# Semaphores that count the row stores of the aggregation blocks in the adjacency residual network

A Trainium2 kernel in raw Bass, reviewed for correctness before it was run.

## The reference

~~~python
import numpy as np
import jax
import jax.numpy as jnp
def _softmax(x, axis=-1):
    return jax.nn.softmax(x, axis=axis)
def _gelu(x):
    return jax.nn.gelu(x, approximate=True)
def _silu(x):
    return jax.nn.silu(x)
def _sigmoid(x):
    return jax.nn.sigmoid(x)
def _layernorm(x, axis=-1, eps=1e-05):
    m = jnp.mean(x, axis=axis, keepdims=True)
    v = jnp.var(x, axis=axis, keepdims=True)
    return (x - m) / jnp.sqrt(v + eps)
def _scatter_add(tgt, idx, src, axis=0):
    return tgt.at[idx].add(src)
def _segment_sum(src, seg, n):
    return jax.ops.segment_sum(src, seg, n)
kernel_name = 'mk_adj_resnorm_d4_adj_r2_622e81'
def setup_inputs(seed: int=0):
    np.random.seed(seed)
    _w = jnp.asarray
    def _rec_inputs():
        import jax
        import jax.numpy as jnp
        _gk = jax.random.key(seed)
        x = -0.0002928 + 1 * jax.random.normal(jax.random.fold_in(_gk, 1), (2048, 256), jnp.float32)
        _a = jax.random.bernoulli(jax.random.fold_in(_gk, 2), 0.000976562, (2048, 2048))
        _af = _a.astype(jnp.float32)
        adj = _af
        return (x, adj)
    x, adj = _rec_inputs()
    def _L0_gnn_setup():
        import jax, jax.numpy as jnp
        import numpy as np
        N = 4096
        D = 256
        L = 2
        NEG_SLOPE = 0.01
        def _gat_layer(x, W, adj):
            proj = x @ W
            Wh, Ws = jnp.split(proj, 2, axis=-1)
            scores = Wh @ Ws.T
            a = jax.nn.softmax(scores, axis=-1) * adj
            out = a @ Wh
            out = out + x
            return jax.nn.leaky_relu(out, NEG_SLOPE)
        key = jax.random.key(seed)
        k1, k2, k3 = jax.random.split(key, 3)
        inputs = jax.random.normal(k1, (N, D), dtype=jnp.float32)
        adj = jax.random.randint(k2, (N, N), 0, 2).astype(jnp.float32)
        W_stack = jax.random.normal(k3, (L, D, 2 * D), dtype=jnp.float32) * (1.0 / np.sqrt(D))
        return {'inputs': inputs, 'adj': adj, 'W_stack': W_stack}
    _L0_gnn_all = _L0_gnn_setup()
    _L0_gnn_in = {k: v for k, v in _L0_gnn_all.items() if k in ('W_stack',)}
    del _L0_gnn_all
    def _L1_gnn_setup():
        import jax, jax.numpy as jnp
        import numpy as np
        N = 4096
        DIN = 256
        DOUT = 256
        key = jax.random.key(seed)
        k1, k2, k3 = jax.random.split(key, 3)
        H_in = jax.random.normal(k1, (N, DIN), dtype=jnp.float32)
        u = jax.random.uniform(k2, (N, N), dtype=jnp.float32)
        upper = (u < 0.005).astype(jnp.float32)
        upper = jnp.triu(upper, k=1)
        A = upper + upper.T
        limit = np.sqrt(6.0 / (DIN + DOUT)).astype(np.float32)
        W = jax.random.uniform(k3, (DIN, DOUT), dtype=jnp.float32, minval=-limit, maxval=limit)
        return {'H_in': H_in, 'A': A, 'W': W}
    _L1_gnn_all = _L1_gnn_setup()
    _L1_gnn_in = {k: v for k, v in _L1_gnn_all.items() if k in ('W',)}
    del _L1_gnn_all
    def _L2_gnn_setup():
        import jax, jax.numpy as jnp
        import numpy as np
        N = 8192
        F_IN = 256
        F_OUT = 256
        key = jax.random.key(seed)
        k = jax.random.split(key, 6)
        h = jax.random.normal(k[0], (N, F_IN), dtype=jnp.float32)
        adj = jax.random.uniform(k[1], (N, N), dtype=jnp.float32)
        W_neigh = jax.random.normal(k[2], (F_OUT, F_IN), dtype=jnp.float32) * (1.0 / np.sqrt(F_IN))
        b_neigh = jax.random.normal(k[3], (F_OUT,), dtype=jnp.float32) * 0.01
        W_self = jax.random.normal(k[4], (F_OUT, F_IN), dtype=jnp.float32) * (1.0 / np.sqrt(F_IN))
        b_self = jax.random.normal(k[5], (F_OUT,), dtype=jnp.float32) * 0.01
        return {'h': h, 'adj': adj, 'W_neigh': W_neigh, 'b_neigh': b_neigh, 'W_self': W_self, 'b_self': b_self}
    _L2_gnn_all = _L2_gnn_setup()
    _L2_gnn_in = {k: v for k, v in _L2_gnn_all.items() if k in ('W_neigh', 'b_neigh', 'W_self', 'b_self')}
    del _L2_gnn_all
    def _L3_gnn_setup():
        import jax, jax.numpy as jnp
        import numpy as np
        N, NFEAT, NHID = (5000, 256, 128)
        key = jax.random.key(seed)
        k_x, k_adj, k_w1, k_b1, k_w2, k_b2 = jax.random.split(key, 6)
        x = jax.random.normal(k_x, (N, NFEAT), dtype=jnp.float32)
        adj = jax.random.uniform(k_adj, (N, N), dtype=jnp.float32)
        s1 = 1.0 / np.sqrt(NHID)
        s2 = 1.0 / np.sqrt(NFEAT)
        W1 = jax.random.uniform(k_w1, (NFEAT, NHID), minval=-s1, maxval=s1, dtype=jnp.float32)
        b1 = jax.random.uniform(k_b1, (NHID,), minval=-s1, maxval=s1, dtype=jnp.float32)
        W2 = jax.random.uniform(k_w2, (NHID, NFEAT), minval=-s2, maxval=s2, dtype=jnp.float32)
        b2 = jax.random.uniform(k_b2, (NFEAT,), minval=-s2, maxval=s2, dtype=jnp.float32)
        return {'x': x, 'adj': adj, 'W1': W1, 'b1': b1, 'W2': W2, 'b2': b2}
    _L3_gnn_all = _L3_gnn_setup()
    _L3_gnn_in = {k: v for k, v in _L3_gnn_all.items() if k in ('W1', 'b1', 'W2', 'b2')}
    del _L3_gnn_all
    return {'x': x, 'adj': adj, 'L0_gnn_W_stack': _L0_gnn_in['W_stack'], 'L1_gnn_W': _L1_gnn_in['W'], 'L2_gnn_W_neigh': _L2_gnn_in['W_neigh'], 'L2_gnn_b_neigh': _L2_gnn_in['b_neigh'], 'L2_gnn_W_self': _L2_gnn_in['W_self'], 'L2_gnn_b_self': _L2_gnn_in['b_self'], 'L3_gnn_W1': _L3_gnn_in['W1'], 'L3_gnn_b1': _L3_gnn_in['b1'], 'L3_gnn_W2': _L3_gnn_in['W2'], 'L3_gnn_b2': _L3_gnn_in['b2']}
def reference(x, adj, L0_gnn_W_stack, L1_gnn_W, L2_gnn_W_neigh, L2_gnn_b_neigh, L2_gnn_W_self, L2_gnn_b_self, L3_gnn_W1, L3_gnn_b1, L3_gnn_W2, L3_gnn_b2):
    import jax
    import jax.numpy as jnp
    def _L0_gnn_ref(inputs, adj, W_stack):
        import jax, jax.numpy as jnp
        import numpy as np
        N = 4096
        D = 256
        L = 2
        NEG_SLOPE = 0.01
        def _gat_layer(x, W, adj):
            proj = x @ W
            Wh, Ws = jnp.split(proj, 2, axis=-1)
            scores = Wh @ Ws.T
            a = jax.nn.softmax(scores, axis=-1) * adj
            out = a @ Wh
            out = out + x
            return jax.nn.leaky_relu(out, NEG_SLOPE)
        x = inputs
        for l in range(W_stack.shape[0]):
            x = _gat_layer(x, W_stack[l], adj)
        return x
    def _L1_gnn_ref(H_in, A, W):
        import jax, jax.numpy as jnp
        import numpy as np
        N = 4096
        DIN = 256
        DOUT = 256
        A_ = A + jnp.eye(A.shape[0], dtype=A.dtype)
        d_inv_sqrt = jax.lax.rsqrt(A_.sum(axis=1))
        A_norm = A_ * d_inv_sqrt[:, None] * d_inv_sqrt[None, :]
        H_out = jnp.matmul(jnp.matmul(A_norm, H_in), W)
        return jax.nn.relu(H_out)
    def _L2_gnn_ref(h, adj, W_neigh, b_neigh, W_self, b_self):
        import jax, jax.numpy as jnp
        import numpy as np
        N = 8192
        F_IN = 256
        F_OUT = 256
        deg = jnp.sum(adj, axis=1, keepdims=True) + 1e-05
        adj_norm = adj / deg
        h_neigh = adj_norm @ h
        out = h_neigh @ W_neigh.T + b_neigh + h @ W_self.T + b_self
        return jax.nn.relu(out)
    def _L3_gnn_ref(x, adj, W1, b1, W2, b2):
        import jax, jax.numpy as jnp
        import numpy as np
        N, NFEAT, NHID = (5000, 256, 128)
        h = jax.nn.relu(adj @ (x @ W1) + b1)
        out = adj @ (h @ W2) + b2
        return out
    x = _layernorm(x + _L0_gnn_ref(x, adj, L0_gnn_W_stack), axis=-1)
    x = _layernorm(x + _L1_gnn_ref(x, adj, L1_gnn_W), axis=-1)
    x = _layernorm(x + _L2_gnn_ref(x, adj, L2_gnn_W_neigh, L2_gnn_b_neigh, L2_gnn_W_self, L2_gnn_b_self), axis=-1)
    x = _layernorm(x + _L3_gnn_ref(x, adj, L3_gnn_W1, L3_gnn_b1, L3_gnn_W2, L3_gnn_b2), axis=-1)
    return x
_drawn_inputs = setup_inputs
def setup_inputs(seed=0):
    import zlib
    import numpy as np
    out = dict(_drawn_inputs(seed))
    spreads = {}
    factors = {'L0_gnn_W_stack': 4.859, 'L2_gnn_b_neigh': 8.0, 'L2_gnn_b_self': 8.0}
    for name, (base, spread) in spreads.items():
        noise = np.random.default_rng([zlib.crc32(name.encode()), seed]).standard_normal(out[name].shape)
        drawn = base * np.exp(spread * noise) if base else spread * noise
        out[name] = jnp.asarray(drawn.astype(out[name].dtype))
    for name, factor in factors.items():
        out[name] = (out[name] * factor).astype(out[name].dtype)
    return out
~~~

## The kernel before

This version deadlocked:

~~~text
DeadlockException: Deadlock detected!
simulate(): machine quiescent with 9 timeline(s) still parked — deadlock:
  core 0 I-11635: parked on SemWait { wait: SyncWait { sync_type: semaphore, id: 240, ant_name: Some("block3_sums_hi"), wait_mode: sem_ge_imm, wait_value: Some(2), wait_reg: None }, receive_overhead_ns: 12 }
  core 0 I-13556: parked on SemWait { wait: SyncWait { sync_type: semaphore, id: 96, ant_name: Some("barrier_Pool_Activation_PE_DVE_SP_gather"), wait_mode: sem_ge_imm, wait_value: Some(4), wait_reg: None }, receive_overhead_ns: 8 }
  core 0 I-13597: parked on SemWait { wait: SyncWait { sync_type: semaphore, id: 212, ant_name: Some("agg_rows_ready"), wait_mode: sem_ge_reg, wait_value: None, wait_reg: Some("SP_tmp_701") }, receive_overhead_ns: 0 }
  core 0 I-4058: parked on SemWait { wait: SyncWait { sync_type: semaphore, id: 213, ant_name: Some("agg_rows_stored_0"), wait_mode: sem_ge_imm, wait_value: Some(272), wait_reg: None }, receive_overhead_ns: 8 }
  core 0 I-4060: parked on DeviceAcquire { device: Engine { engine: Activation, component: WAIT_STAGE }, role: OTHER, parts: DeviceParts { mask: 65535, mode: 0 } }
  core 0 I-4062: parked on DeviceAcquire { device: Engine { engine: Activation, component: WAIT_STAGE }, role: OTHER, parts: DeviceParts { mask: 65535, mode: 0 } }
  core 0 I-4064: parked on DeviceAcquire { device: Engine { engine: Activation, component: WAIT_STAGE }, role: OTHER, parts: DeviceParts { mask: 65535, mode: 0 } }
[cut]
~~~

Parts that the change does not touch are left out, as marked.

~~~python
from contextlib import ExitStack
import concourse.bass as bass
from concourse import mybir
F32 = mybir.dt.float32
F32R = mybir.dt.float32r
I32 = mybir.dt.int32
BF16 = mybir.dt.bfloat16
ALU = mybir.AluOpType
ACT = mybir.ActivationFunctionType
AX = mybir.AxisListType
P = 128
LN_EPS = 1e-5
DEG_EPS = 1e-5
SLOPE = 0.01
def before(b, u, n=1):
    for _ in range(n):
        b, u = (b, 0) if u else (b - 2, 1)
    return b, u
def inside(b, u, tiles):
    return not isinstance(b, int) or 0 <= b + u < tiles
def after(b, u):
    return (b + 2, 0) if u else (b, 1)
# ... lines 23 to 34 left out
def adjacency_resnet(nc, x, adj, w_gat, w_gcn, w_neigh, b_neigh, w_self, b_self, w1, b1, w2, b2, out):
    N, D = x.shape
    NT = N // P
    KT = D // P
    CH = 512
    NCH = N // CH
    TPC = CH // P
    LAYERS = w_gat.shape[0]
    AHEAD = NT // NCH
    RING = 4
    QUARTERS = 4
    PIECES = [(q * TPC, (q + 1) * TPC) for q in range(NCH - 1)] + [(NT - TPC, NT - 2), (NT - 2, NT)]
    HID = w1.shape[1]
# ... lines 48 to 51 left out
    xs_dram = nc.dram_tensor("features_scratch", (N, D), F32, kind="Internal").ap()
    rs_dram = nc.dram_tensor("self_term_scratch", (N, D), F32, kind="Internal").ap()
    a16_dram = nc.dram_tensor("adjacency_halves", (N, N), BF16, kind="Internal").ap()
# ... lines 55 to 58 left out
    with ctx:
        def sem(name):
            return ctx.enter_context(nc.semaphore(name))
        def sb(name, shape, dt=F32, scope=ctx):
            return scope.enter_context(nc.sbuf_tensor(name, shape, dt))
# ... lines 64 to 86 left out
        stats = [norms[:, u, 0:6] for u in range(2)]
        mvt = [norms[:, u, 6:8] for u in range(2)]
        mv = sb("mv", [P, NT, 2])
        sd = sb("sd", [P, NT])
        rstd = sb("rstd", [P, NT])
        bits = sb("bits", [P, NT])
        degp = sb("degree_parts", [P, 2, 2])
        lowbits = sb("lowbits", [P, 1])
        anylow = sb("anylow", [1, 1], I32)
        const = sb("constants", [P, 3])
        eps, one, spent = const[:, 0:1], const[:, 1:2], const[:, 2:3]
        row = sb("row_values", [P, 2, 2 * NCH + 3])
        mx = [row[:, u, 0:NCH] for u in range(2)]
        rs = [row[:, u, NCH:2 * NCH] for u in range(2)]
        nmax = [row[:, u, 2 * NCH:2 * NCH + 1] for u in range(2)]
        rsum = [row[:, u, 2 * NCH + 1:2 * NCH + 2] for u in range(2)]
        rinv = [row[:, u, 2 * NCH + 2:2 * NCH + 3] for u in range(2)]
        dsq = sb("dsq", [P, NT])
        rst = sb("rst", [P, D])
        weight = ExitStack()
        w1h = sb("w1h", [P, KT, D], F32R, weight)
        w1l = sb("w1l", [P, KT, D], F32R, weight)
        weight.close()
        rin = [sb(f"rin{u}", [P, D]) for u in range(2)]
        bout = sb("bout", [P, D])
        bhid = sb("bhid", [P, HID])
        part = sb("low_part", [P, KT * D * 2 - 3 * D - HID])
        gat = ExitStack()
        xtall_h = sb("xtall_h", [P, KT, N], F32R, gat)
        xtall_l = sb("xtall_l", [P, KT, N], F32R, gat)
        wg_h = sb("wg_h", [P, KT, 2 * D], F32R, gat)
        wg_l = sb("wg_l", [P, KT, 2 * D], F32R, gat)
        arow16 = sb("arow16", [P, N], BF16, gat)
        wst_h = sb("wst_h", [P, KT, N], F32R, gat)
        wst_l = sb("wst_l", [P, KT, N], F32R, gat)
        wht = sb("wht", [P, KT, N], F32, gat)
        whs_h = [sb(f"whs_h{u}", [P, KT, P], F32R, gat) for u in range(2)]
        whs_l = [sb(f"whs_l{u}", [P, KT, P], F32R, gat) for u in range(2)]
        val = sb("val", [P, NT, 2 * D], F32R, gat)
        prob = [sb(f"prob{u}", [P, N], F32, gat) for u in range(2)]
        arow = [sb(f"arow{u}", [P, N], F32, gat) for u in range(2)]
        stat = [sb(f"stationary{u}", [P, N], F32R, gat) for u in range(2)]
        ringh = [stat[0][:, c * CH:(c + 1) * CH] for c in range(NCH)]
        ringl = [stat[1][:, c * CH:(c + 1) * CH] for c in range(NCH)]
        wht_g = prob[0][:, KT * 2 * D:KT * (2 * D + CH)].rearrange("p (k n) -> p k n", k=KT)
        wg_raw = prob[0][:, 0:KT * 2 * D].rearrange("p (k n) -> p k n", k=KT)
        wn_raw = arow[0][:, 0:KT * D].rearrange("p (k n) -> p k n", k=KT)
        ws_raw = arow[0][:, KT * D:2 * KT * D].rearrange("p (k n) -> p k n", k=KT)
        w1_raw = arow[0][:, 2 * KT * D:3 * KT * D].rearrange("p (k n) -> p k n", k=KT)
        w3a_raw = arow[0][:, 3 * KT * D:3 * KT * D + KT * HID].rearrange("p (k n) -> p k n", k=KT)
        w3b_raw = arow[0][:, 3 * KT * D + KT * HID:3 * KT * D + KT * HID + D]
        bs_raw = arow[1][:, 0:D]
        gat.close()
        pm = sb("pm", [P, NT, 2 * D], F32R)
        quick = ExitStack()
        at16 = [sb(f"at16_{r}", [P, NT, P], BF16, quick) for r in range(RING)]
        adjr = sb("adjr", [P, NT, N], F32R, quick)
        quick.close()
        moved = ExitStack()
        pme = sb("pme", [P, NT, 2 * HID], F32R, moved)
        moved.close()
        across = ExitStack()
        fsum_h = sb("fsum_h", [P, N], F32R, across)
        fsum_l = sb("fsum_l", [P, N], F32R, across)
        across.close()
        slow = ExitStack()
        adjt = sb("adjt", [P, NT, N], F32, slow)
        turned = ExitStack()
        nat_all = sb("nat", [P, NCH, CH], F32, turned)
        nat = [nat_all[:, c, :] for c in range(NCH)]
        turned.close()
        gring = [sb(f"general_stationary{u}", [P, N], F32R, slow) for u in range(2)]
        gringh = [gring[0][:, c * CH:(c + 1) * CH] for c in range(NCH)]
        gringl = [gring[1][:, c * CH:(c + 1) * CH] for c in range(NCH)]
        slow.close()
        scores = ctx.enter_context(nc.psum_tensor("scores", [P, N], F32))
        tb = [ctx.enter_context(nc.psum_tensor(f"tb{i}", [P, CH], F32)) for i in range(2)]
        ob0 = ctx.enter_context(nc.psum_tensor("ob0", [P, CH], F32))
        xb0 = ctx.enter_context(nc.psum_tensor("xb0", [P, CH], F32))
        ob = [ob0, scores[:, 0:CH]]
        xb = [xb0, scores[:, CH:2 * CH]]
        jb = [scores[:, 2 * CH:3 * CH], scores[:, 3 * CH:4 * CH]]
        sums = [ob[0], ob[1], tb[0], tb[1]]
        BANKS = len(sums)
        GROUPS = [(0, 4), (4, 8), (8, 12), (12, 14), (14, 16)]
        fbank = sums + [xb[0]]
        pbank = jb + [xb[1]]
        LEAD = [0, 4, 8, 11, 13]
        passed = {e: sem(f"waits_passed_{e}") for e in ("sync", "gpsimd", "scalar", "vector")}
        s_id = sem("identity_ready")
        s_idr = sem("identity_r_ready")
        s_cst = sem("constants_ready")
        s_x = [sem(f"features_loaded_{g}") for g in range(NCH)]
        s_wraw = sem("weights_loaded")
        s_bias = sem("self_biases_loaded")
        s_bsum = sem("self_bias_sum_ready")
        s_wh = sem("weights_hi_ready")
        s_wl = sem("weights_lo_ready")
        s_w2t = sem("block2_weights_transposed")
        s_w2h = sem("block2_weights_hi_ready")
        s_w2l = sem("block2_weights_lo_ready")
        s_x0t = sem("input_transposed")
        s_x0h = sem("input_transposed_hi")
        s_x0l = sem("input_transposed_lo")
        s_wgraw = [sem(f"gat_weight_loaded_{l}") for l in range(LAYERS)]
        s_wgh = [sem(f"gat_weight_hi_{l}") for l in range(LAYERS)]
        s_wgl = [sem(f"gat_weight_lo_{l}") for l in range(LAYERS)]
        sems, counted = {}, {}
        def counter(name, total):
            if name not in sems:
                sems[name], counted[name] = sem(name), 0
            signal = Signal(sems[name], counted[name])
            counted[name] += total
            return signal
        class Gat:
            def __init__(self, l):
                def s(name, total):
                    return counter(f"gat_{name}", total)
                self.prod = s("projection_done", 4 * NCH + 1)
                self.staged = s("wht_staged", KT * NCH + 1)
                self.kept = s("wht_kept", NCH + 1)
                self.wsh = s("wst_hi", KT * NCH)
                self.wsl = s("wst_lo", KT * NCH + 1)
                self.vt = s("values_transposed", 2 * NCH)
                self.vh = s("values_hi", 2 * NCH)
                self.vl = s("values_lo", 2 * NCH + 1)
                self.adj = [s(f"adjacency_loaded_{u}", 8 * NT) for u in range(2)]
                self.xres = [s(f"residual_loaded_{u}", 8 * NT * (l == LAYERS - 1)) for u in range(2)]
                self.qh = s("query_hi", NT)
                self.q = s("query_ready", NT)
                self.sc = s("scores_ready", 4 * NT)
                self.mx = s("chunk_max", 4 * NT)
                self.nmax = s("row_max", NT)
                self.ex = s("exp_done", 4 * NT)
                self.msk = s("masked", 4 * NT)
                self.cast = s("adjacency_cast", 2 * NT * (l == 0))
                self.deg = s("degree_summed", NT * (l == 0))
                self.cmp = s("adjacency_compared", NT * (l == 0))
                self.tr = s("probs_transposed", 4 * NT)
                self.ah = s("probs_hi", 4 * NT)
                self.al = s("probs_lo", 4 * NT)
                self.av = s("values_summed", 4 * NT)
                self.rsum = s("row_sum", NT)
                self.rinv = s("row_sum_inverse", NT)
                self.tmp = s("lo_half_scaled", NT)
                self.z = s("attention_scaled", NT)
                self.zx = s("residual_added", NT)
                self.new = s("rows_ready", NT)
                self.rows = s("rows_kept", NT)
                self.stat = s("statistics", NT * (l == LAYERS - 1))
                self.aggr = s("tile_mean_variance", NT * (l == LAYERS - 1))
                self.mv = s("mean_variance", NT * (l == LAYERS - 1))
                self.xtr = s("rows_transposed", NT * (l < LAYERS - 1))
                self.xth = s("rows_transposed_hi", NT * (l < LAYERS - 1))
                self.xtl = s("rows_transposed_lo", NT * (l < LAYERS - 1))
        G = [Gat(l) for l in range(LAYERS)]
        s_a16 = sem("adjacency_halves_stored")
        s_at = [sem(f"adjacency_turned_{r}") for r in range(RING)]
        s_conv = sem("adjacency_widened")
        s_bits = sem("inexact_counts_ready")
        s_any = sem("inexact_counts_summed")
        s_flag = sem("inexact_flag_ready")
        s_dpl = sem("degree_plus_eps")
        s_dsq = sem("degree_root")
        s_dinv = sem("degree_inverses")
        s_spent = sem("exp_table_kept_loaded")
        s_sd0 = sem("norm0_deviation")
        s_rstd0 = sem("norm0_inverse")
        n_new = sem("norm0_rows")
        n_out = [sem(f"norm0_rows_stored_{u}") for u in range(2)]
        n_xtr = sem("norm0_transposed")
        n_xth = sem("norm0_hi")
        n_xtl = sem("norm0_lo")
        n_prj = sem("block1_projection")
        n_ph = sem("norm0_moving_hi")
        n_pl = sem("norm0_moving_lo")
        class Agg:
            def __init__(self, name, width, proj, norm, load_self, last):
                def s(what, total):
                    return counter(f"agg_{what}", total)
                c = name == "block1"
                self.name, self.w, self.proj, self.norm = name, width, proj, norm
                self.load_self, self.last = load_self, last
                self.nat = [s(f"adjacency_chunk{p}_loaded", 16 * NT * c) for p in range(NCH)]
                self.xres = [s(f"residual_loaded_{u}", 8 * NT * norm) for u in range(2)]
                self.rin = [s(f"self_term_loaded_{u}", 8 * NT * load_self) for u in range(2)]
                self.tr = s("adjacency_transposed", 4 * NT * c)
                self.kept = s("adjacency_kept", 4 * NT * c)
                self.ah = s("adjacency_hi", 4 * NT)
                self.al = s("adjacency_lo", 4 * NT)
                self.mm = s("sums_done", 4 * NT)
                self.tmp = s("lo_half_ready", NT)
                self.r = s("sum_ready", NT)
                self.rb = s("term_added", NT * (not c))
                self.y = s("residual_added", NT * norm)
                self.stat = s("statistics", NT * norm)
                self.mv = s("mean_variance", NT * norm)
                self.sd = s("deviation", NT * norm)
                self.rstd = s("deviation_inverse", NT * norm)
                self.new = s("rows_ready", NT)
                self.out = [s(f"rows_stored_{u}", 8 * NT * norm) for u in range(2)]
                self.xtr = s("rows_transposed", NT * bool(proj))
                self.xth = s("rows_hi", NT * bool(proj))
                self.xtl = s("rows_lo", NT * bool(proj))
                self.prj = s("projection_done", NT * bool(proj))
                self.pk = s("projection_kept", NT * bool(proj))
                self.rt = s("self_term_ready", NT * c)
                self.rout = s("self_term_stored", 16 * NT * c)
                self.ph = sem(f"agg_moving_hi_{name}")
                self.pl = sem(f"agg_moving_lo_{name}")
                self.done = sem(f"agg_tile_sums_done_{name}")
        C = Agg("block1", D, (w2h, w2l, KT, 2 * D), True, False, False)
        Dg = Agg("block2", D, (w3ah, w3al, KT, HID), True, True, False)
        E = Agg("block3a", HID, None, False, False, False)
        F = Agg("block3b", HID, (w3bh, w3bl, 1, D), True, False, True)
        aggs = [C, Dg, E, F]
        s_bt = sem("block3_biases_loaded")
        s_last = sem("block1_last_tile_chunks_done")
        s_self = sem("self_loops_ready")
        s_loop = sem("self_loops_added")
        s_part = sem("block3_moving_low_parts")
        s_emov = sem("block3_moving_ready")
        s_fh = sem("block3_sums_hi")
        s_fl = sem("block3_sums_lo")
        s_shift = sem("block3_shift_ready")
        s_kb = sem("block3_residual_biased")
        def attention_bank(b, u):
            return jb[1] if isinstance(b, int) and b + u == NT - 1 else ob0
        def n_banks(t):
            bank = xb[t % 2] if isinstance(t, int) and t >= NT - 4 else xb0
            return bank[:, 0:D], bank[:, D:2 * D]
        def middle(eng, slot):
            with eng.Fori(2, NT // 2 - 1) as half:
                slot(2 * half, 0)
                slot(2 * half, 1)
        def unrolled(slot):
            for b in range(4, NT - 2, 2):
                slot(b, 0)
                slot(b, 1)
        block = ctx.enter_context(nc.Block())
        @block.sync
        def _(sp):
            per_k = "(k p) n -> p k n"
            for g in range(NCH):
                sp.dma_start(keep[:, g * TPC:(g + 1) * TPC, :], x_all[:, g * TPC:(g + 1) * TPC, :]).then_inc(s_x[g], 16)
                if g == 0:
                    sp.dma_start(wg_raw, w_gat[0].rearrange(per_k, p=P)).then_inc(s_wgraw[0], 16)
            sp.dma_start(wn_raw, w_neigh.rearrange(per_k, p=P)).then_inc(s_wraw, 16)
            sp.dma_start(ws_raw, w_self.rearrange(per_k, p=P)).then_inc(s_wraw, 16)
            sp.dma_start(w1_raw, w_gcn.rearrange(per_k, p=P)).then_inc(s_wraw, 16)
            sp.dma_start(w3a_raw, w1.rearrange(per_k, p=P)).then_inc(s_wraw, 16)
            sp.dma_start(w3b_raw, w2).then_inc(s_wraw, 16)
            sp.dma_start(bsum[:, :], b_neigh[None, :].to_broadcast([P, D])).then_inc(s_bias, 16)
            sp.dma_start(bs_raw, b_self[None, :].to_broadcast([P, D])).then_inc(s_bias, 16)
            for l, g in enumerate(G):
                if l:
                    ge(sp, G[l - 1].tr, 4 * (NT - 1))
                    sp.dma_start(wg_raw, w_gat[l].rearrange(per_k, p=P)).then_inc(s_wgraw[l], 16)
                def load(b, u):
                    t = b + u
                    ge(sp, g.msk, 4 * t - 4)
                    if not isinstance(t, int):
                        alone(sp, passed["sync"])
                    if l == 0:
                        ge(sp, g.cmp, t - 1)
                        if not isinstance(t, int):
                            alone(sp, passed["sync"])
                    sp.dma_start(arow[u][:, :], adj_rows[t]).then_inc(g.adj[u].sem, 16)
                    if l == LAYERS - 1:
                        ge(sp, g.rows, t - 1)
                        sp.dma_start(xres[u][:, :], x_rows[t]).then_inc(g.xres[u].sem, 16)
                def store_halves(b, u):
                    if l == 0:
                        t = b + u
                        ge(sp, g.cast, 2 * t + 2)
                        if not isinstance(t, int):
                            alone(sp, passed["sync"])
                        sp.dma_start(a16_rows[t], arow16[:, :]).then_inc(s_a16, 16)
                if l == 0:
                    sp.wait_ge(s_wl, 3)
                    sp.wait_ge(s_w2t, 2)
                    sp.wait_ge(s_bsum, 1)
                else:
                    ge(sp, G[l - 1].msk, 4 * NT)
                    ge(sp, G[l - 1].cmp, NT)
                load(0, 0)
                load(0, 1)
                if l < LAYERS - 1:
                    store_halves(0, 0)
                    with sp.Fori(1, NT // 2) as half:
                        b = 2 * half
                        store_halves(*before(b, 0))
                        load(b, 0)
                        store_halves(b, 0)
                        load(b, 1)
                    store_halves(NT - 2, 1)
            def turn_halves(t):
                sp.wait_ge(s_a16, 16 * NT)
                if t < RING - 1:
                    ge(sp, G[-1].prod, 4 * NCH + 1)
                elif t < RING:
                    ge(sp, G[-1].sc, 4 * NT)
                else:
                    sp.wait_ge(s_conv, QUARTERS * (t - RING + 1))
                sp.dma_start_transpose(at16[t % RING][:, :, :], a16_rows[t]).then_inc(s_at[t % RING], 16)
            def store0(t, u):
                sp.wait_ge(n_new, t + 1)
                sp.dma_start(xs_rows[t], xs[u][:, :]).then_inc(n_out[u], 16)
            load(2, 0)
            for t in range(RING - 1):
                turn_halves(t)
            load(2, 1)
            with sp.Fori(2, NT // 2) as half:
                b = 2 * half
                for u in range(2):
                    load(b, u)
                    store0(b + u - 4, u)
            turn_halves(RING - 1)
            store0(NT - 4, 0)
            store0(NT - 3, 1)
            turn_halves(RING)
            turn_halves(RING + 1)
            store0(NT - 2, 0)
            turn_halves(RING + 2)
            turn_halves(RING + 3)
            store0(NT - 1, 1)
            for u in range(2):
                sp.wait_ge(n_out[u], 16 * NT // 2)
            def load_nat(t, c):
                ge(sp, C.tr, 4 * t + c - 3)
                sp.dma_start(nat[c], adj_rows[t][:, c * CH:(c + 1) * CH]).then_inc(C.nat[c].sem, 16)
            def stages(quick):
                for k, a in enumerate(aggs):
                    prev = aggs[k - 1] if k else None
                    if a.load_self:
                        ge(sp, prev.rout, 16 * NT)
                    if k == 0:
                        sp.wait_ge(n_prj, NT)
                        sp.dma_start(bout[:, :], b2[None, :].to_broadcast([P, D])).then_inc(s_bt, 16)
                        sp.dma_start(bhid[:, :], b1[None, :].to_broadcast([P, HID])).then_inc(s_bt, 16)
                    def load_res(b, u):
                        t = b + u
                        if a is Dg and isinstance(t, int) and t < 2:
                            return
                        if a.norm and not (quick and a is F):
                            ge(sp, a.y, t - 1)
                            sp.dma_start(xres[u][:, :], xs_rows[t]).then_inc(a.xres[u].sem, 16)
                        if a.load_self:
                            sp.dma_start(rin[u][:, :], rs_rows[t]).then_inc(a.rin[u].sem, 16)
                    def store(b, u):
                        t = b + u
                        if a.norm and not (quick and a is Dg):
                            ge(sp, a.new, t + 1)
                            dst = out_rows if a.last else xs_rows
                            sp.dma_start(dst[t], xs[u][:, :]).then_inc(a.out[u].sem, 16)
                    def store_self(b, u):
                        t = b + u
                        if a is C:
                            ge(sp, a.rt, t + 1)
                            sp.dma_start(rs_rows[t], rst[:, :]).then_inc(a.rout.sem, 16)
                    if k and a.norm and not (quick and a is F):
                        src = aggs[k - 1] if aggs[k - 1].norm else aggs[k - 2]
                        for u in range(2):
                            ge(sp, src.out[u], 8 * NT)
                    def slot(b, u, fin=True):
                        if a.last:
                            if inside(*before(b, u, 4), NT):
                                store(*before(b, u, 4))
                            load_res(b, u)
                            return
                        if fin:
                            store(*before(b, u, 2))
                        load_res(b, u)
                        if quick and a is C and b + u + 2 * RING < NT:
                            turn_halves(b + u + 2 * RING)
                        if fin:
                            store_self(*before(b, u, 2))
                    slot(0, 0, fin=False)
                    slot(0, 1, fin=False)
                    slot(2, 0)
                    slot(2, 1)
                    if quick and a is C:
                        for b in range(4, NT, 2):
                            slot(b, 0)
                            slot(b, 1)
                    else:
                        with sp.Fori(2, NT // 2) as half:
                            slot(2 * half, 0)
                            slot(2 * half, 1)
                    if a.last:
                        store(NT - 4, 0)
                        store(NT - 4, 1)
                    for u in range(2):
                        if a is C:
                            ge(sp, C.y, NT - 1 + u)
                            ge(sp, C.out[u], 16)
                            sp.dma_start(xres[u][:, :], xs_rows[u]).then_inc(Dg.xres[u].sem, 16)
                            ge(sp, C.rout, 16 * (u + 1))
                            sp.dma_start(rin[u][:, :], rs_rows[u]).then_inc(Dg.rin[u].sem, 16)
                        store(NT - 2, u)
                        store_self(NT - 2, u)
# ... lines 488 to 509 left out
        def _(pool):
# ... lines 511 to 534 left out
            for l, g in enumerate(G):
# ... lines 536 to 559 left out
                def keep_rows(b, u):
                    if l < LAYERS - 1:
                        ge(pool, g.new, b + u + 1)
                        alone(pool, passed["gpsimd"])
                        nc.gpsimd.tensor_copy(keep[:, b + u, :], xs[u][:, :]).then_inc(g.rows.sem, 1)
                def slot(b, u, main=True, nxt=True, av=True, fin=True):
                    if fin:
# ... lines 567 to 1008 left out
        def _(dve):
# ... lines 1010 to 1053 left out
            def layer(l, g, previous):
# ... lines 1055 to 1073 left out
                if l:
# ... lines 1075 to 1090 left out
                    nc.vector.reciprocal(dinv[:, :], dsq[:, :]).then_inc(s_dinv, 1)
                    ge(dve, G[0].rows, NT)
                    ge(dve, G[0].xtr, NT)
                else:
# ... lines 1095 to 1144 left out
                def finish(b, u):
                    t = b + u
                    ge(dve, g.zx, t + 1)
                    if l == LAYERS - 1:
                        nc.vector.scalar_tensor_tensor(keep[:, t, :], zb[u][:, :], SLOPE, zb[u][:, :],
                                                       ALU.mult, ALU.max).then_inc(g.new.sem, 1)
                        return
                    ge(dve, g.rows, t - 1)
                    ge(dve, g.xtr, t - 1)
                    nc.vector.scalar_tensor_tensor(xs[u][:, :], zb[u][:, :], SLOPE, zb[u][:, :],
                                                   ALU.mult, ALU.max).then_inc(g.new.sem, 1)
                def finish2(b, u):
# ... lines 1157 to 1159 left out
                    nc.vector.tensor_tensor(keep[:, t, :], keep[:, t, :], xres[u][:, :], ALU.add)\
                        .then_inc(g.rows.sem, 1)
                def finish3(b, u):
                    t = b + u
                    ge(dve, g.rows, t + 1)
                    ge(dve, g.aggr, t - 1)
                    alone(dve, passed["vector"])
# ... lines 1167 to 1571 left out
        def _(pe):
# ... lines 1573 to 1615 left out
            def layer(l, g, previous):
# ... lines 1617 to 1682 left out
                def attend(b, u, c):
# ... lines 1684 to 1695 left out
                    last.then_inc(g.av.sem, 1)
                def rows(b, u):
                    if l < LAYERS - 1:
                        t = b + u
# ... lines 1700 to 1705 left out
                def slot(b, u, main=True, av=True, fin=True, norm=True, last=False):
# ... lines 1707 to 1716 left out
                    if fin:
                        rows(*before(b, u, 2))
                    if norm and l == LAYERS - 1:
                        n_rows(b + u - 4, u)
# ... lines 1721 to 1768 left out
                if l < LAYERS - 1:
# ... lines 1770 to 1772 left out
                    attend(NT - 2, 1, 1)
                    rows(NT - 2, 0)
                    attend(NT - 2, 1, 2)
                    attend(NT - 2, 1, 3)
# ... lines 1777 to 1802 left out
            def parts(k, a):
                prev = aggs[k - 1] if k else None
                def begin(b, u, c):
# ... lines 1806 to 1811 left out
                    if c == 0:
                        ge(pe, a.r, t - 1)
                def rows(b, u):
                    t = b + u
                    if a.proj:
# ... lines 1817 to 1825 left out
                def project(b, u):
                    t = b + u
                    if a.proj:
# ... lines 1829 to 1839 left out
                        exact3(jb[u][:, 0:width], [(xt_h[u][:, h, :], xt_l[u][:, h, :], wh3[:, h, :], wl3[:, h, :])
                                                   for h in range(kt)]).then_inc(a.prj.sem, 1)
                return begin, rows, project
            def general():
                n_rows(NT - 1, 1)
# ... lines 1845 to 1851 left out
                for k, a in enumerate(aggs):
                    begin, rows, project = parts(k, a)
                    w = a.w
                    def main_sum(b, u, c):
# ... lines 1856 to 1867 left out
                    def slot(b, u, main=True, ep=True, fin=True):
# ... lines 1869 to 1873 left out
                        if ep:
                            rows(*before(b, u))
                    slot(0, 0, ep=False, fin=False)
                    slot(0, 1, fin=False)
# ... lines 1878 to 1884 left out
            def exact():
# ... lines 1886 to 1977 left out
                def tile(t):
                    return t // 2 * 2, t % 2
                def body(k, rows, project):
                    ended = iter([(step, i) for i in range(NT) for step in (rows, project)])
                    def steps(n):
                        for _ in range(n):
# ... lines 1984 to 2039 left out
_INS = ["x", "adj", "L0_gnn_W_stack", "L1_gnn_W", "L2_gnn_W_neigh", "L2_gnn_b_neigh", "L2_gnn_W_self",
        "L2_gnn_b_self", "L3_gnn_W1", "L3_gnn_b1", "L3_gnn_W2", "L3_gnn_b2"]
def kernel(**inputs):
# ... lines 2043 to 2048 left out
    for name in _INS:
        a = _np.ascontiguousarray(inputs[name])
        arrays[f"in_{name}"] = a
        args.append(nc.dram_tensor(f"in_{name}", a.shape, _mybir.dt.from_np(a.dtype), kind="ExternalInput").ap())
    shape = inputs["x"].shape
    args.append(nc.dram_tensor("out_rows", shape, _mybir.dt.float32, kind="ExternalOutput").ap())
# ... lines 2055 to 2058 left out
~~~

## The change

The four aggregation passes share named semaphores, and each pass starts its waits from a base equal to the totals declared by the passes before it. The exact-adjacency path keeps block 2's rows on chip and does not store them, so the shared store count falls short of the base that the last pass uses. The change gives the last pass its own pair of store semaphores, `agg_result_stored_0` and `agg_result_stored_1`. Its waits then count only the stores of the final output, on both the exact and the general path.

~~~diff
--- before.py
+++ after.py
@@ -283,9 +283,9 @@
                 self.mv = s("mean_variance", NT * norm)
                 self.sd = s("deviation", NT * norm)
                 self.rstd = s("deviation_inverse", NT * norm)
                 self.new = s("rows_ready", NT)
-                self.out = [s(f"rows_stored_{u}", 8 * NT * norm) for u in range(2)]
+                self.out = [s(f"{'result' if last else 'rows'}_stored_{u}", 8 * NT * norm) for u in range(2)]
                 self.xtr = s("rows_transposed", NT * bool(proj))
                 self.xth = s("rows_hi", NT * bool(proj))
                 self.xtl = s("rows_lo", NT * bool(proj))
                 self.prj = s("projection_done", NT * bool(proj))
~~~

## The check

The check is the build for the chip, then a run in the instruction-level simulator with its race detector on. The run must end, and the outputs must be finite and agree with the reference within bounds. The ways it can end:

A. it passes
B. a data race: two accesses to the same memory (SBUF, PSUM or DRAM) that nothing orders, a PSUM bank conflict among them
C. a semaphore race: a wait that different increments can meet, or an increment or clear that is not ordered with a wait and can change what the wait sees
D. deadlock or hang: instructions wait on each other for ever, whether the build finds the cycle, the simulator stops, or the run times out
E. NaN or inf turns up in an output or on the way
F. wrong values: finite, but they differ from the reference by more than the check allows
G. a read of memory that was never written or still holds another tile's data, or an access out of bounds
H. the build refuses the kernel: no space, an operand or instruction that the hardware rules do not allow, or a check of the builder such as low-precision accumulation
I. the chip stops the program with an error

## The review, before the run

**The earlier hang.** NT is 16, so each normalising pass declares `8 * NT * norm` = 128 per store semaphore. With the shared name, C had base 0, Dg base 128 and F base 256.

On the quick path `if a.norm and not (quick and a is Dg)` skips Dg's stores, so the semaphore stood at 128 when F began. After F's store of tile 0 it could reach only 144. The parked wait asks for 272 = 256 + 16, which is F's wait before `xs[0]` is written again for tile 2. The mismatch is real and explains that wait.

**New counts.** `last` is true only for F, so F's `counter` call creates a new key with base 0. The tile 2 wait becomes 16, which one store of tile 0 meets. E's total is still 0, and C and Dg keep bases 0 and 128.

In SP's F pass the first four slots store nothing, because `inside(*before(b, u, 4), NT)` is false. `sp.Fori(2, NT // 2)` covers b = 4 to 14 and stores tiles 0 to 11. `store(NT - 4, 0)` and `store(NT - 4, 1)` add 12 and 13, and the closing loop adds 14 and 15. That is eight stores of 16 per parity, so 128 on each semaphore, which meets any final wait of `8 * NT`.

**Lost ordering through the shared semaphore.** A shared base can also order F's first writes of `xs[u]` after the previous pass's stores.
- Quick path: the previous version got past b = 0 without stopping at 256, so no such wait was in force there. The last earlier stores from `xs` are C's. SP waits for them with `ge(sp, src.out[u], 8 * NT)` before Dg's residual loads from tile 2 on, and F's writes follow those loads through the Dg pass.
- General path: SP waits for Dg.out at 128 + 128 = 256 before it issues F's residual loads. F's normalised rows depend on those loads. This path is built but not taken for a 0/1 adjacency.

**Mixed increments.** Each F semaphore has one producer queue, SP. The Trainium skill's page on DMA warns that two transfers in flight on one semaphore can make a partial count look complete. Here the store of tile t + 2 follows a rewrite of `xs[u]` that has waited for the store of tile t, so the stores of one parity do not overlap.

**Semaphore space.** Counting creations in order, `agg_rows_ready` is number 112 from zero and has id 212, so the ids start at 100. The same count puts `block3_sums_hi` at 240, as reported, and the last one, `block3_residual_biased`, at 243. Two more end at 245, inside the 256 per core that the Trainium skill's overview gives. The barrier sits at 96, outside this range.

**Syntax and scope.** The nested quotes are legal. `last` is an argument of `__init__`, so the comprehension can see it.

**Other skipped events.** F's residual loads are skipped on the quick path. No later pass uses `agg_residual_loaded`, and SP skips both the wait and the load. SP's stores wait on F.new with base 48, so C, Dg and E must each give 16 `rows_ready` increments on the quick path. E's increments lie in lines left out. The report shows SP parked on this semaphore against a register, so it does not say whether SP waited for tile 0 or tile 2. Tile 2 fits the diagnosis, and PE's wait for `block3_sums_hi` at 2 fits a ScalarE held inside the first group.

**Least trust.** F.new's base, which rests on lines left out, and the later tile groups of F, which the previous run did not finish, deserve the least trust. Their PSUM banks, `fbank` and `pbank`, change hands in code that is not shown. No access before the hang was reported as a race.

**Numerics and layout.** No shape, dtype or address changes. The hi/lo float32r splits are as before.

Chances: A 0.73, B 0.07, C 0.03, D 0.10, E 0.01, F 0.03, G 0.01, H 0.02, I 0.00.

Forecast: A

## The result

The version passed the check.

## Why

**What held the previous version.** `8 * NT * norm` is 128, and the three normalising passes C, Dg and F shared one name per parity. Their bases were 0, 128 and 256, because `counter` adds each total when the pass is declared.

On the exact path, `if a.norm and not (quick and a is Dg)` drops all of Dg's stores. C leaves each semaphore at 128, so one F store brings it only to 144.

SP's code for F comes in this order: four slots with no store, then `sp.Fori(2, NT // 2)`. In its first trip b is 4, and `before(4, 0, 4)` counts back to tile 0. Each `store` waits first for that tile's `rows_ready`.

On the other side, a wait asks for 272 = 256 + 16, which is one F store above F's base. Three timelines queue behind it for the Activation engine's wait stage, so the waiter is most likely ScalarE. Its code is left out. That it stands before the rewrite of `xs[0]` for tile 2 is inferred from the number.

So ScalarE waits for a count that SP's stores cannot reach, since even all eight F stores of that parity would bring it only to 256, while SP waits for a row not yet made. In SP's printed code on the exact path, only the loop of F waits for `rows_ready` against a register. C is unrolled, and Dg and E store nothing. The value 272 also points to the exact path: with Dg's 128 counted, one F store would have met it.

**Why the new counts hold.** `last` is true for F alone, so F gets a fresh key with base 0. The wait becomes 16, and the store of tile 0 meets it. The loop stores tiles 0 to 11 and the tail stores 12 to 15. That is eight per parity, or 128, the declared total.

**Order kept without the shared count.** C's stores read `xs[u]`. SP passes `ge(sp, src.out[u], 8 * NT)` for C before Dg's loads from tile 2 on, so C's stores have landed long before F writes `xs`. On the general path the same line waits for Dg at 256 before F's residual loads. C and Dg keep their names and bases.

**Counts the change leaves alone.** `self.new` is still shared, with base 48 for F. C, Dg and E must each signal 16 rows on the exact path. Those lines are left out, and the completed run settles it for that path. The two extra semaphores end at id 245 by the review's count, and the build accepted them.

**Slips that would have broken it.**
- A new name for all passes alike would keep base 256 and the same hang.
- Renaming only parity 0 would leave the waits of parity 1 counting up from a base of 256, while on the exact path the stores of C and F together make no more than 256.
- Setting Dg's declared total to zero would mend the exact path. On the general path Dg's real stores, worth 128 on each semaphore, would then meet F's waits early, and `xs[u]` could be overwritten during a store (not run).

**Not settled.** The general path is not run in anything shown. The later tile groups of F and their PSUM banks lie in code left out; only the pass speaks for them.

## On a chip

Nothing shown ran on a chip, and the general path is not run even in the simulator. The Trainium skill's page on DMA says that only the full 16 means a transfer has landed; F's known wait is at 16, and by the review's reading stores of one parity do not overlap, so the change itself adds no reliance on a partial count. PSUM bank timing in the late groups of F stays open, since that code is left out.

## The review in hindsight

The review forecast A, and that was right. The deciding step was to read 272 as "256 + 16" and to set it against 128 + 16 = 144 from the stores that really happen. It then asked what the shared base might have been ordering, and closed that on both paths with `ge(sp, src.out[u], 8 * NT)`. The id count, tied to 212 and 240 in the report, closed the question of space.

One step is a little too wide: "so no such wait was in force there". The report is cut, showing seven of nine parked timelines. It proves that the engine parked at 272 had no earlier wait at 256 on that semaphore, but not that no other engine had one. The conclusion did not depend on it, because the Dg load chain orders C's stores first.

The review left D at 0.10 for F's `rows_ready` base and the later groups. Those rest on lines left out, so the doubt was fair.

## What to carry to other kernels

When several passes share a counting semaphore and each pass's base is the sum of declared totals, compare every declared total with the increments each path really makes. A path that skips a declared event leaves later bases too high, and a wait on them may be met late or not at all. When a pass gets its own semaphore instead, recount its waits from zero and find which line still orders the buffers that the old shared count might have protected.
